# A change to a kernel

A Trainium2 kernel in raw Bass for eight cores. Each change is traced through the code before it is run; then its result is given, and at the end why.

## The inputs

From the reference program:

~~~python
kernel_name = 'mk_prb_d1_jaxref_1024_da5eb3'
def setup_inputs(seed: int = 0):
    np.random.seed(seed)
    _w = jnp.asarray
    def _L0_attn_setup():
        import jax, jax.numpy as jnp
        import numpy as np
        import math
        B, T, E, H = (2, 2048, 1024, 16)
        D = E // H
        def _l2norm(t):
            n = jnp.linalg.norm(t, axis=-1, keepdims=True)
            return t / jnp.maximum(n, 1e-12)
        key = jax.random.key(seed)
        ks = jax.random.split(key, 8)
        s = 1.0 / math.sqrt(E)
        x = jax.random.normal(ks[0], (B, T, E), dtype=jnp.float32)
        Wq = jax.random.normal(ks[1], (E, E), dtype=jnp.float32) * s
        Wk = jax.random.normal(ks[2], (E, E), dtype=jnp.float32) * s
        Wv = jax.random.normal(ks[3], (E, E), dtype=jnp.float32) * s
        Wa = jax.random.normal(ks[4], (E, H), dtype=jnp.float32) * s
        Wg = jax.random.normal(ks[5], (E, E), dtype=jnp.float32) * s
        Wo = jax.random.normal(ks[6], (E, E), dtype=jnp.float32) * s
        A_log = jnp.linspace(0.0, math.log(16.0), H, dtype=jnp.float32)
        dt_bias = jnp.zeros((H,), dtype=jnp.float32)
        rms_w = jnp.ones((D,), dtype=jnp.float32)
        return {'x': x, 'Wq': Wq, 'Wk': Wk, 'Wv': Wv, 'Wa': Wa, 'Wg': Wg, 'Wo': Wo, 'A_log': A_log, 'dt_bias': dt_bias, 'rms_w': rms_w}
    _L0_attn_in = _L0_attn_setup()
    def _L0_ffn_setup():
        import jax, jax.numpy as jnp
        import numpy as np
        EPS = 1e-05
        def rmsnorm(x):
            var = jnp.mean(jnp.square(x), axis=-1, keepdims=True)
            return x * jax.lax.rsqrt(var + 1e-06)
        def activation_quant(x):
            scale = 127.0 / jnp.clip(jnp.max(jnp.abs(x), axis=-1, keepdims=True), EPS, None)
            return jnp.clip(jnp.round(x * scale), -128, 127) / scale
        def weight_quant(w):
            scale = 1.0 / jnp.clip(jnp.mean(jnp.abs(w)), EPS, None)
            return jnp.clip(jnp.round(w * scale), -1, 1) / scale
        def bitlinear(x, w, b):
            xn = rmsnorm(x)
            xq = xn + jax.lax.stop_gradient(activation_quant(xn) - xn)
            wq = w + jax.lax.stop_gradient(weight_quant(w) - w)
            return jnp.einsum('bsi,oi->bso', xq, wq) + b
        key = jax.random.key(seed)
        k1, k2, k3 = jax.random.split(key, 3)
        B, S, D, H = (4, 2048, 1024, 4096)
        x = jax.random.normal(k1, (B, S, D), dtype=jnp.float32)
        w1 = jax.random.normal(k2, (H, D), dtype=jnp.float32) * D ** (-0.5)
        b1 = jnp.zeros((H,), dtype=jnp.float32)
        w2 = jax.random.normal(k3, (D, H), dtype=jnp.float32) * H ** (-0.5)
        b2 = jnp.zeros((D,), dtype=jnp.float32)
        return {'x': x, 'w1': w1, 'b1': b1, 'w2': w2, 'b2': b2}
    _L0_ffn_in = _L0_ffn_setup()
    _d = {
        "L0_attn_x": _L0_attn_in["x"],
        "L0_attn_Wq": _L0_attn_in["Wq"],
        "L0_attn_Wk": _L0_attn_in["Wk"],
        "L0_attn_Wv": _L0_attn_in["Wv"],
        "L0_attn_Wa": _L0_attn_in["Wa"],
        "L0_attn_Wg": _L0_attn_in["Wg"],
        "L0_attn_Wo": _L0_attn_in["Wo"],
        "L0_attn_A_log": _L0_attn_in["A_log"],
        "L0_attn_dt_bias": _L0_attn_in["dt_bias"],
        "L0_attn_rms_w": _L0_attn_in["rms_w"],
        "L0_ffn_w1": _L0_ffn_in["w1"],
        "L0_ffn_b1": _L0_ffn_in["b1"],
        "L0_ffn_w2": _L0_ffn_in["w2"],
        "L0_ffn_b2": _L0_ffn_in["b2"],
    }
    _x0 = _d["L0_attn_x"]
    _d["L0_attn_x"] = jax.random.normal(jax.random.fold_in(jax.random.key(seed), 1), (8, 4096, 1024), dtype=_x0.dtype)
    del _x0
    return _d
~~~

## The kernel

This version passes the check below. Parts that the changes do not touch are left out, as marked.

~~~python
import contextlib
import numpy as np
import ml_dtypes
import concourse.bass as bass
import concourse.mybir as mybir
from concourse.alu_op_type import AluOpType
from concourse.bass_utils import run_bass_kernel_spmd
F32 = mybir.dt.float32
BF16 = mybir.dt.bfloat16
I8 = mybir.dt.int8
I32 = mybir.dt.int32
F8 = mybir.dt.float8e4
AF = mybir.ActivationFunctionType
AX = mybir.AxisListType.X
OP = AluOpType
T, C, NCH, E, H, D, FF = 4096, 128, 32, 1024, 16, 64, 4096
NEG = -3.0e38
class Chain:
    def __init__(self, sem):
        self.sem = sem
        self.n = 0
    def on(self, inst, by=1):
        inst.then_inc(self.sem, by)
        self.n += by
def build_program():
    nc = bass.Bass("TRN2", target_bir_lowering=False,
                   detect_race_conditions=False)
    dx = nc.dram_tensor("x", [T, E], F32, kind="ExternalInput").ap()
    dWq = nc.dram_tensor("Wq", [E, E], F32, kind="ExternalInput").ap()
    dWk = nc.dram_tensor("Wk", [E, E], F32, kind="ExternalInput").ap()
    dWv = nc.dram_tensor("Wv", [E, E], F32, kind="ExternalInput").ap()
    dWg = nc.dram_tensor("Wg", [E, E], F32, kind="ExternalInput").ap()
    dWo = nc.dram_tensor("Wo", [E, E], F32, kind="ExternalInput").ap()
    dWa = nc.dram_tensor("Wa", [E, H], F32, kind="ExternalInput").ap()
    dAlog = nc.dram_tensor("A_log", [1, H], F32, kind="ExternalInput").ap()
    dDtb = nc.dram_tensor("dt_bias", [1, H], F32, kind="ExternalInput").ap()
    dRms = nc.dram_tensor("rms_w", [D, 1], F32, kind="ExternalInput").ap()
    dW1t = nc.dram_tensor("w1t", [E, FF], F32, kind="ExternalInput").ap()
    dW2t = nc.dram_tensor("w2t", [FF, E], F32, kind="ExternalInput").ap()
    dB1 = nc.dram_tensor("b1", [1, FF], F32, kind="ExternalInput").ap()
    dB2 = nc.dram_tensor("b2", [1, E], F32, kind="ExternalInput").ap()
    dTri = nc.dram_tensor("tri", [128, 128], F32, kind="ExternalInput").ap()
    dMsk = nc.dram_tensor("maskneg", [128, 128], BF16, kind="ExternalInput").ap()
    dBlkh = nc.dram_tensor("blkh", [128, 128], BF16, kind="ExternalInput").ap()
    dBlkht = nc.dram_tensor("blkht", [16, 1024], BF16, kind="ExternalInput").ap()
    dIdb = nc.dram_tensor("identb", [128, 128], BF16, kind="ExternalInput").ap()
    dIdf = nc.dram_tensor("identf", [128, 128], F32, kind="ExternalInput").ap()
    dOnp = nc.dram_tensor("onespar", [128, 2], BF16, kind="ExternalInput").ap()
    dOne1 = nc.dram_tensor("ones1", [1, 128], F32, kind="ExternalInput").ap()
    dOnec = nc.dram_tensor("onescol", [128, 1], F32, kind="ExternalInput").ap()
    dy = nc.dram_tensor("y", [T, E], F32, kind="ExternalOutput").ap()
    sXq = nc.dram_tensor("scr_xq", [T, E], BF16).ap()
    sAtt = nc.dram_tensor("scr_att", [T, E], BF16).ap()
    sG = nc.dram_tensor("scr_g", [T, E], BF16).ap()
    sW1q = nc.dram_tensor("scr_w1q", [E, FF], F8).ap()
    sW2q = nc.dram_tensor("scr_w2q", [FF, E], F8).ap()
    es = contextlib.ExitStack()
    esA = contextlib.ExitStack()
    sb = lambda n, s, dt=F32: es.enter_context(nc.sbuf_tensor(n, s, dt))
    sbA = lambda n, s, dt=F32: esA.enter_context(nc.sbuf_tensor(n, s, dt))
    psA = lambda n, s, dt=F32: esA.enter_context(nc.psum_tensor(n, s, dt))
    sem = lambda n: es.enter_context(nc.semaphore(n))
    IDB = sb("IDB", [128, 128], BF16)
    WO = sb("WO", [128, 8192], BF16)
    SXI = sb("SXI", [128, NCH])
    NEAB = sb("NEAB", [128, 16])
    coln = ["swc1", "swc1i", "swc2", "swc2i", "tt1", "tt2", "wtot"]
    COL = {n: sb("c_" + n, [128, 1]) for n in coln}
# ... lines 69 to 71 left out
    ACOL = [{n: sb("ac%d_%s" % (p, n), [128, 1]) for n in acoln}
# ... lines 73 to 77 left out
    DUMP = sbA("DUMP", [128, FF], BF16)
    TRI = sbA("TRI", [128, 128])
    MSKN = sbA("MSKN", [128, 128], BF16)
    BLKH = sbA("BLKH", [128, 128], BF16)
    BLKHT = sbA("BLKHT", [16, 1024], BF16)
    IDF = sbA("IDF", [128, 128])
    ONP = sbA("ONP", [128, 2], BF16)
    ONE1 = sbA("ONE1", [1, 128])
    ONEC = sbA("ONEC", [128, 1])
    ALOG = sbA("ALOG", [1, 16])
    DTB = sbA("DTB", [1, 16])
    RMSC = sbA("RMSC", [128, 1])
    WQ = sbA("WQ", [128, 8192], BF16)
    WK = sbA("WK", [128, 8192], BF16)
    WV = sbA("WV", [128, 8192], BF16)
    WG = sbA("WG", [128, 8192], BF16)
    WAB = sbA("WAB", [128, 128], BF16)
    WSTG = sbA("WSTG0", [128, E])
    WST = sbA("WST", [128, FF // 2])
    WQP = sbA("WQP", [128, FF // 2], I8)
    WQT = sbA("WQT", [128, FF // 2], F8)
    WABS = sbA("WABS", [128, 32])
    XCH = sbA("XCH0", [128, E])
    XN32P = [sbA("XN32_%d" % i, [128, E]) for i in range(2)]
    TRND = sbA("TRND", [128, E])
    XQI5 = sbA("XQI5", [128, 512], I32)
    XNF = sbA("XNF", [128, E], BF16)
    XQB = [sbA("XQB%d" % i, [128, E], BF16) for i in range(2)]
    QF = sbA("QF", [128, E], BF16)
    QSQ = sbA("QSQ", [128, E], BF16)
    QTF = sbA("QTF", [128, E], BF16)
    QTH = sbA("QTH", [128, E], BF16)
    KB = sbA("KB", [128, E], BF16)
    KHI = sbA("KHI", [128, E], BF16)
    KSQ = sbA("KSQ", [128, E], BF16)
    KHF = sbA("KHF", [128, E], BF16)
    KHT = sbA("KHT", [128, E], BF16)
    VB = sbA("VB", [128, E], BF16)
    GB = [sbA("GB%d" % i, [128, E], BF16) for i in range(2)]
    ATB = [sbA("ATB%d" % i, [128, E], BF16) for i in range(2)]
    EUW = sbA("EUW", [128, E])
    EBF = [sbA("EBF%d" % i, [128, 128], BF16) for i in range(4)]
    PBF = [sbA("PBF%d" % i, [128, 128], BF16) for i in range(4)]
    MSB = sbA("MSB", [64, E])
    MS128 = sbA("MS128", [128, E], BF16)
    MTMP = sbA("MTMP", [64, E])
    LA = sbA("LA", [128, 16])
    CUMT = sbA("CUMT", [128, 16])
    CUMF = sbA("CUMF", [16, 128])
    WNT = sbA("WNT", [128, 16])
    WNF = sbA("WNF", [16, 128])
    UFM = sbA("UFM", [16, 128])
    EUS = sbA("EUS", [16, 128])
    EWS = sbA("EWS", [16, 128])
    EUHI = sbA("EUHI", [16, 128], BF16)
    EULO = sbA("EULO", [16, 128], BF16)
    EWHI = sbA("EWHI", [16, 128], BF16)
    EWLO = sbA("EWLO", [16, 128], BF16)
    T16A = sbA("T16A", [16, 128])
    T16B = sbA("T16B", [16, 128])
    UFLAT = sbA("UFLAT", [1, 2048])
    EGROW = sbA("EGROW", [1, 16])
    GROW = sbA("GROW", [1, 16])
    EGC = sbA("EGC", [64, 16])
    SATT = sbA("SATT", [128, 16])
    NSA = sbA("NSA", [128, 16])
    PQS = psA("PQS", [128, 1024])
    PK = psA("PK", [128, 1024])
    PVG = psA("PVG", [128, 1024])
    PSM = psA("PSM", [128, 512])
    PSM2 = psA("PSM2", [128, 512])
    esA.close()
    sbB = lambda n, s, dt=F32: es.enter_context(nc.sbuf_tensor(n, s, dt))
    psB = lambda n, s, dt=F32: es.enter_context(nc.psum_tensor(n, s, dt))
    W1Q = sbB("W1Q", [128, 8 * FF], F8)
    W2Q = sbB("W2Q", [128, 32 * E], F8)
    B1BC = sbB("B1BC", [128, FF])
    B2BC = sbB("B2BC", [128, E])
    HG = sbB("HG", [128, FF])
    HQI = [sbB("HQI%d" % i, [128, FF], I8) for i in range(2)]
    HQB = [sbB("HQB%d" % i, [128, E], BF16) for i in range(2)]
    HQF = [sbB("HQF%d" % i, [128, E], BF16) for i in range(2)]
    XQF = [sbB("XQF%d" % i, [128, 8, 128], BF16) for i in range(2)]
    ATBB = [sbB("ATBB%d" % i, [128, E], BF16) for i in range(2)]
    GBB = [sbB("GBB%d" % i, [128, E], BF16) for i in range(2)]
    XRES = [sbB("XRES%d" % i, [128, E]) for i in range(2)]
    TH = sbB("TH", [128, E])
    GT2 = sbB("GT2", [128, E], BF16)
    ATG = sbB("ATG", [128, E], BF16)
    ATGF = sbB("ATGF", [128, E], BF16)
    XB = sbB("XB", [128, E])
    RES = sbB("RES", [128, E])
    YOUT = [sbB("YOUT%d" % i, [128, E]) for i in range(2)]
    DUMPB = sbB("DUMPB", [128, E], BF16)
    A1ALL = sbB("A1ALL", [128, NCH])
    HMX = sbB("HMX", [128, 4])
    HSS = [sbB("HSS%d" % i, [128, 4]) for i in range(2)]
    bcoln = ["mxh", "ssh", "m2h", "sqm", "r2h", "smx", "rm2", "t1", "t2"]
    BCOL = {n: sbB("b_" + n, [128, 1]) for n in bcoln}
    QS2 = [sbB("QS2_%d" % i, [128, 1]) for i in range(2)]
    A2 = [sbB("A2_%d" % i, [128, 1]) for i in range(2)]
    PH = [psB("PH%d" % i, [128, 512]) for i in range(2)]
    PY = psB("PY", [128, 1024])
    PYW = psB("PYW", [128, 1024])
    PT = [psB("PT%d" % i, [128, 1024], BF16) for i in range(2)]
    d_const, d_bias = sem("d_const"), sem("d_bias")
    d_stg, d_wst, d_x = sem("d_stg"), sem("d_wst"), sem("d_x")
    d_sxq = [sem("d_sxq0"), sem("d_sxq1")]
    d_sg = [sem("d_sg0"), sem("d_sg1")]
    d_satt = [sem("d_satt0"), sem("d_satt1")]
    d_grow, d_uflat, d_ms = sem("d_grow"), sem("d_uflat"), sem("d_ms")
# ... lines 189 to 234 left out
    s_gl = sem("s_gl")
    s_hsq, s_hmax = sem("s_hsq"), sem("s_hmax")
    s_bch, s_m2h, s_sqm, s_qs2, s_a2 = (sem("s_bch"), sem("s_m2h"), sem("s_sqm"),
                                        sem("s_qs2"), sem("s_a2"))
    s_hqi = sem("s_hqi")
    s_hqb = sem("s_hqb")
    s_pt = sem("s_pt")
    s_hqfa, s_hqfd = sem("s_hqfa"), sem("s_hqfd")
    s_th, s_gt2, s_atg, s_atgf, s_pyw, s_xb, s_res = (
        sem("s_th"), sem("s_gt2"), sem("s_atg"), sem("s_atgf"), sem("s_pyw"),
        sem("s_xb"), sem("s_res"))
    s_py = sem("s_py")
    s_yout = sem("s_yout")
    consts = [(TRI[:], dTri), (MSKN[:], dMsk), (BLKH[:], dBlkh),
              (BLKHT[:], dBlkht), (IDB[:], dIdb), (IDF[:], dIdf),
              (ONP[:], dOnp), (ONE1[:], dOne1), (ONEC[:], dOnec),
              (ALOG[:], dAlog), (DTB[:], dDtb),
              (RMSC[0:64, :], dRms), (RMSC[64:128, :], dRms)]
    NCONST = 16 * len(consts)
    W4 = [(dWk, WK), (dWq, WQ), (dWv, WV), (dWg, WG)]
    def pieces(c):
        if c < 8:
            return [("abs", 0, 2 * c + j) for j in range(2)]
        if c < 16:
            return [("quant", 0, 2 * (c - 8) + j) for j in range(2)]
        if c < 24:
            return [("abs", 1, 4 * (c - 16) + j) for j in range(4)]
        return [("quant", 1, 4 * (c - 24) + j) for j in range(4)]
    def wpiece(which, idx, src):
        if which == 0:
            i, hh = idx // 2, idx % 2
            return src[i * 128:(i + 1) * 128, hh * 2048:(hh + 1) * 2048], 2048
        return src[idx * 128:(idx + 1) * 128, :], 1024
    NABS = [0, 16, 32]
    def sp(e):
# ... lines 270 to 287 left out
        def load_x(c):
            if c:
                e.wait_ge(s_xss, c)
                e.wait_ge(s_trnd, c)
            e.dma_start(out=XCH[:], in_=dx[c * C:(c + 1) * C, :]).then_inc(d_x, 16)
        load_x(0)
        wdone = 0
        for c in range(NCH):
            if c + 1 < NCH:
                load_x(c + 1)
            for kind, which, idx in pieces(c):
                src = dW1t if which == 0 else dW2t
                if kind == "abs":
                    if wdone:
                        if idx == 0 and which == 1:
                            e.wait_ge(s_wqp, 16)
                        elif idx:
                            e.wait_ge(s_wabs, NABS[which] + idx)
                else:
                    if idx == 0:
                        e.wait_ge(s_wabs, 16 if which == 0 else 48)
                    else:
                        e.wait_ge(s_wqp, (0 if which == 0 else 16) + idx)
                sl, cw = wpiece(which, idx, src)
                e.dma_start(out=WST[:, 0:cw], in_=sl).then_inc(d_wst, 16)
# ... lines 313 to 322 left out
        for i in range(8):
            e.dma_start(out=W1Q[:, i * FF:(i + 1) * FF],
                        in_=sW1q[i * 128:(i + 1) * 128, :]).then_inc(d_w1, 16)
        def load_b(c):
            p = c % 2
            if c >= 2:
                e.wait_ge(s_ph, 8 * (c - 1))
            e.dma_start_transpose(out=XQF[p][:], in_=sXq[c * C:(c + 1) * C, :]).then_inc(d_xqf[p], 16)
            if c >= 2:
                e.wait_ge(s_gt2, c - 1)
            e.dma_start(out=GBB[p][:], in_=sG[c * C:(c + 1) * C, :]).then_inc(d_gbb[p], 16)
            if c >= 2:
                e.wait_ge(s_atg, c - 1)
            e.dma_start(out=ATBB[p][:], in_=sAtt[c * C:(c + 1) * C, :]).then_inc(d_atb[p], 16)
            if c >= 2:
                e.wait_ge(s_xb, c - 1)
            e.dma_start(out=XRES[p][:], in_=dx[c * C:(c + 1) * C, :]).then_inc(d_xres[p], 16)
        load_b(0)
        e.dma_start(out=B1BC[:], in_=dB1.broadcast_to([128, FF])).then_inc(d_bias, 16)
        e.dma_start(out=B2BC[:], in_=dB2.broadcast_to([128, E])).then_inc(d_bias, 16)
        for i in range(32):
            e.dma_start(out=W2Q[:, i * E:(i + 1) * E],
                        in_=sW2q[i * 128:(i + 1) * 128, :]).then_inc(d_w2, 16)
        for c in range(NCH + 1):
            if c + 1 < NCH:
                load_b(c + 1)
            if c >= 1:
                b = c - 1
                e.wait_ge(s_yout, b + 1)
                e.dma_start(out=dy[b * C:(b + 1) * C, :], in_=YOUT[b % 2][:]).then_inc(d_y[b % 2], 16)
        e.wait_ge(d_y[0], 16 * (NCH // 2))
        e.wait_ge(d_y[1], 16 * (NCH // 2))
    def pool(e):
        def store_xq(c):
            e.wait_ge(s_xq, c + 1)
            e.dma_start(out=sXq[c * C:(c + 1) * C, :], in_=XQB[c % 2][:]).then_inc(d_sxq[c % 2], 16)
        store_xq(0)
        wq = 0
        for c in range(NCH):
# ... lines 362 to 377 left out
            for kind, which, idx in pieces(c):
                if kind == "quant":
                    wq += 1
                    dst, cw = wpiece(which, idx, sW1q if which == 0 else sW2q)
                    e.wait_ge(s_wqp, wq)
                    e.dma_start(out=dst, in_=WQT[:, 0:cw]).then_inc(d_swq, 16)
        e.wait_ge(d_bias, 32)
        for c in range(NCH):
            e.wait_ge(d_xres[c % 2], 16 * (c // 2 + 1))
            if c:
                e.wait_ge(s_res, c)
            e.tensor_add(XB[:], XRES[c % 2][:], B2BC[:]).then_inc(s_xb, 1)
    def pe(e):
        e.wait_ge(d_const, NCONST)
# ... lines 392 to 396 left out
        for c in range(NCH):
# ... lines 398 to 407 left out
            if c:
                e.wait_ge(s_ebf, 16 * c)
            for kt in range(8):
                e.matmul(PSM[:, 32:48], XNF[:, kt * 128:(kt + 1) * 128],
                         WAB[:, kt * 16:(kt + 1) * 16], start=(kt == 0), stop=False)
            e.matmul(PSM[:, 32:48], ONE1[:], DTB[:], start=False, stop=True).then_inc(s_pwa, 1)
            if c:
                e.wait_ge(s_ms, c)
            for mm in range(8):
                for kt in range(8):
                    m = e.matmul(PK[:, mm * 128:(mm + 1) * 128],
                                 WK[:, kt * E + mm * 128: kt * E + (mm + 1) * 128],
                                 XNF[:, kt * 128:(kt + 1) * 128],
                                 start=(kt == 0), stop=(kt == 7))
            m.then_inc(s_pk, 1)
            for mm in range(8):
                for kt in range(8):
                    m = e.matmul(PQS[:, mm * 128:(mm + 1) * 128],
                                 WQ[:, kt * E + mm * 128: kt * E + (mm + 1) * 128],
                                 XNF[:, kt * 128:(kt + 1) * 128],
                                 start=(kt == 0), stop=(kt == 7))
            m.then_inc(s_pq, 1)
            if c:
                e.wait_ge(s_ao, c)
            for ns in range(2):
                for kt in range(8):
                    m = e.matmul(PVG[:, ns * 512:(ns + 1) * 512],
                                 XNF[:, kt * 128:(kt + 1) * 128],
                                 WV[:, kt * E + ns * 512: kt * E + (ns + 1) * 512],
                                 start=(kt == 0), stop=(kt == 7))
            m.then_inc(s_pv, 1)
            e.wait_ge(s_vb, c + 1)
            for ns in range(2):
                for kt in range(8):
                    m = e.matmul(PVG[:, ns * 512:(ns + 1) * 512],
                                 XNF[:, kt * 128:(kt + 1) * 128],
# ... lines 444 to 488 left out
            for i in range(8):
                m = e.transpose(PSM2.bitcast(BF16)[:, i * 128:(i + 1) * 128],
                                KHF[:, i * 128:(i + 1) * 128], IDB[:])
            m.then_inc(s_pkht, 1)
            e.wait_ge(s_kht, c + 1)
# ... lines 494 to 499 left out
            for r in range(2):
                if r:
                    e.wait_ge(s_pbf, 16 * c + 8)
                for s_ in range(8):
                    h = 8 * r + s_
                    f = h // 2
                    if h % 2 == 0:
                        m = e.matmul(PQS[:, s_ * 128:(s_ + 1) * 128],
                                     KB[0:64, f * 128:(f + 1) * 128],
                                     QF[0:64, f * 128:(f + 1) * 128],
                                     start=True, stop=True)
                    else:
                        m = e.matmul(PQS[:, s_ * 128:(s_ + 1) * 128],
                                     KHI[:, f * 128:(f + 1) * 128],
# ... lines 514 to 516 left out
                for b4 in range(2):
                    h0 = 8 * r + 4 * b4
                    PU = PSM if b4 == 0 else PSM2
                    if r:
                        e.wait_ge(s_ebf, 16 * c + 4 * b4 + 4)
                    for j in range(4):
                        h = h0 + j
                        e.matmul(PU[:, j * 128:(j + 1) * 128], ONE1[:],
                                 UFLAT[0:1, h * 128:(h + 1) * 128],
                                 start=True, stop=False)
                        m = e.matmul(PU[:, j * 128:(j + 1) * 128], IDB[:], MSKN[:],
                                     start=False, stop=True)
                    m.then_inc(s_pdec, 1)
                    e.wait_ge(s_pbf, 16 * c + h0 + 4)
                    for j in range(4):
# ... lines 532 to 535 left out
                        if h % 2 == 0:
                            e.matmul(PVG[:, h * 64:(h + 1) * 64],
                                     QTF[0:64, f * 128:(f + 1) * 128],
                                     MS128[0:64, h * 64:(h + 1) * 64],
                                     start=False, stop=True)
                        else:
                            e.matmul(PVG[:, h * 64:(h + 1) * 64],
                                     QTH[:, f * 128:(f + 1) * 128],
# ... lines 544 to 549 left out
            if c in (8, 24):
                w = 0 if c == 8 else 1
                e.wait_ge(s_wtot, w + 1)
                e.matmul(PSM[0:1, 496:497], COL["wtot"][:], ONEC[:],
# ... lines 554 to 563 left out
        e.wait_ge(d_w1, 16 * 8)
        def hidden(c, os):
            n = 8 * c + os
            if n >= 2:
                e.wait_ge(s_hb, n - 1)
            for kt in range(8):
                m = e.matmul(PH[os % 2][:], XQF[c % 2][:, kt, :],
                             W1Q[:, kt * FF + os * 512: kt * FF + (os + 1) * 512],
                             start=(kt == 0), stop=(kt == 7))
            m.then_inc(s_ph, 1)
        def bank(b, k):
            return PT[(5 * b + k) % 2]
        def turn_quarter(b, q, k):
            e.wait_ge(s_hqb, 4 * b + q + 1)
            for i in range(8):
                m = e.transpose(bank(b, k)[:, i * 128:(i + 1) * 128],
                                HQB[q % 2][:, i * 128:(i + 1) * 128], IDB[:])
            m.then_inc(s_pt, 1)
        def quarter(b, q):
            if q % 2 == 0:
                e.wait_ge(s_hqfa, 2 * b + q // 2 + 1)
            else:
                e.wait_ge(s_hqfd, 2 * b + q // 2 + 1)
            for i in range(8):
                kt = q * 8 + i
                for ns in range(2):
                    m = e.matmul(PY[:, ns * 512:(ns + 1) * 512],
                                 HQF[q % 2][:, i * 128:(i + 1) * 128],
                                 W2Q[:, kt * E + ns * 512: kt * E + (ns + 1) * 512],
                                 start=(kt == 0), stop=(kt == 31))
            m.then_inc(s_py, 1)
        for c in range(NCH + 1):
            b = c - 1
            if c < NCH:
                e.wait_ge(d_xqf[c % 2], 16 * (c // 2 + 1))
                for os in range(6):
                    hidden(c, os)
            if b >= 0:
                if b:
                    e.wait_ge(s_hqfd, 2 * b)
                    e.wait_ge(s_hqfa, 2 * b)
                turn_quarter(b, 0, 0)
            if c < NCH:
                hidden(c, 6)
            if b >= 0:
                e.wait_ge(s_atg, b + 1)
                for i in range(8):
                    m = e.transpose(bank(b, 1)[:, i * 128:(i + 1) * 128],
                                    ATG[:, i * 128:(i + 1) * 128], IDB[:])
                m.then_inc(s_pt, 1)
            if c < NCH:
                hidden(c, 7)
            if b >= 0:
                if b == 0:
                    e.wait_ge(d_w2, 16 * 32)
                e.wait_ge(s_hqfa, 2 * b + 1)
                turn_quarter(b, 1, 2)
                if b:
                    e.wait_ge(s_yout, b)
                quarter(b, 0)
                e.wait_ge(s_atgf, b + 1)
                turn_quarter(b, 2, 3)
                quarter(b, 1)
                e.wait_ge(s_hqfd, 2 * b + 1)
                turn_quarter(b, 3, 4)
                quarter(b, 2)
                if b:
                    e.wait_ge(s_res, b)
                for kt in range(8):
                    for ns in range(2):
                        m = e.matmul(PYW[:, ns * 512:(ns + 1) * 512],
                                     ATGF[:, kt * 128:(kt + 1) * 128],
                                     WO[:, kt * E + ns * 512: kt * E + (ns + 1) * 512],
                                     start=(kt == 0), stop=(kt == 7))
                m.then_inc(s_pyw, 1)
                quarter(b, 3)
    def dve(e):
        ch = Chain(s_vch)
        def step(inst):
            ch.on(inst)
        def own():
            e.wait_ge(s_vch, ch.n)
# ... lines 646 to 743 left out
        for c in range(NCH):
# ... lines 745 to 854 left out
            if c in (8, 24):
                w = 0 if c == 8 else 1
                e.wait_ge(s_wabs, 16 if w == 0 else 48)
                e.tensor_reduce(out=COL["wtot"][:], in_=WABS[:, 0:(16 if w == 0 else 32)],
                                axis=AX, op=OP.add).then_inc(s_wtot, 1)
                e.wait_ge(s_pwtot, w + 1)
                e.tensor_scalar(out=COL["tt2"][0:1, :], in0=PSM[0:1, 496:497],
                                scalar1=1.0 / (E * FF), scalar2=1e-5, op0=OP.mult,
                                op1=OP.max).then_inc(s_wmean, 1)
                e.wait_ge(s_pwmean, w + 1)
                si, so = ("swc1i", "swc1") if w == 0 else ("swc2i", "swc2")
                step(e.tensor_copy(out=COL[si][:], in_=PSM[:, 497:498]))
                own()
                e.reciprocal(out=COL[so][:], in_=COL[si][:]).then_inc(s_swc, 1)
            for kind, which, idx in pieces(c):
                if kind == "quant":
                    wq += 1
                    _, cw = wpiece(which, idx, dW1t if which == 0 else dW2t)
                    e.wait_ge(s_wqi, wq)
                    e.tensor_scalar(out=WST[:, 0:cw], in0=WQP[:, 0:cw],
# ... lines 875 to 896 left out
        e.wait_ge(d_bias, 32)
        def bias(c, os):
            n = 8 * c + os
            e.wait_ge(s_ph, n + 1)
            if c and os % 2 == 0:
                e.wait_ge(s_hqi, 4 * (c - 1) + os // 2 + 1)
            e.scalar_tensor_tensor(out=HG[:, os * 512:(os + 1) * 512], in0=PH[os % 2][:],
                                   scalar=A1ALL[:, c:c + 1],
                                   in1=B1BC[:, os * 512:(os + 1) * 512],
                                   op0=OP.mult, op1=OP.add).then_inc(s_hb, 1)
        def largest(c, pr):
            e.wait_ge(s_gl, 4 * c + pr + 1)
            e.reduce_max(out=HMX[:, pr:pr + 1], in_=HG[:, pr * 1024:(pr + 1) * 1024],
                         axis=AX, apply_absolute_value=True).then_inc(s_hmax, 1)
        SETS = (0, 2, 3, 4)
        def cast(b, q):
            n = 4 * b + q
            e.wait_ge(s_hqi, n + 1)
            if q >= 2:
                e.wait_ge(s_pt, 5 * b + SETS[q - 2] + 1)
            elif b:
                e.wait_ge(s_pt, 5 * (b - 1) + SETS[q + 2] + 1)
            e.tensor_copy(out=HQB[q % 2][:],
                          in_=HQI[b % 2][:, q * 1024:(q + 1) * 1024]).then_inc(s_hqb, 1)
        def evac_quarter(b, q):
            e.wait_ge(s_pt, 5 * b + SETS[q] + 1)
            if q == 3:
                e.wait_ge(s_py, 4 * b + 2)
            elif b:
                e.wait_ge(s_py, 4 * b)
            e.tensor_copy(out=HQF[1][:], in_=PT[(5 * b + SETS[q]) % 2][:]).then_inc(s_hqfd, 1)
        def gate(b):
            e.wait_ge(s_th, b + 1)
            e.wait_ge(d_gbb[b % 2], 16 * (b // 2 + 1))
            if b:
                e.wait_ge(s_atg, b)
            e.scalar_tensor_tensor(out=GT2[:], in0=TH[:], scalar=1.0, in1=GBB[b % 2][:],
                                   op0=OP.add, op1=OP.mult).then_inc(s_gt2, 1)
            e.wait_ge(s_gt2, b + 1)
            e.wait_ge(d_atb[b % 2], 16 * (b // 2 + 1))
            if b:
                e.wait_ge(s_pt, 5 * (b - 1) + 2)
            e.tensor_mul(ATG[:], ATBB[b % 2][:], GT2[:]).then_inc(s_atg, 1)
        def evac_att(b):
            e.wait_ge(s_pt, 5 * b + 2)
            if b:
                e.wait_ge(s_pyw, b)
            e.tensor_copy(out=ATGF[:], in_=PT[(5 * b + 1) % 2][:]).then_inc(s_atgf, 1)
        def scales(c):
            p = c % 2
            e.wait_ge(s_hmax, 4 * c + 4)
            bch.on(e.reduce_max(out=col["mxh"], in_=HMX[:], axis=AX))
            e.wait_ge(s_hsq, 4 * c + 4)
            bch.on(e.reduce_sum(out=col["ssh"], in_=HSS[p][:], axis=AX))
            e.wait_ge(s_bch, bch.n)
            e.tensor_scalar(out=col["m2h"], in0=col["ssh"], scalar1=1.0 / FF,
                            scalar2=1e-6, op0=OP.mult, op1=OP.add).then_inc(s_m2h, 1)
            e.wait_ge(s_sqm, c + 1)
            bch.on(e.reciprocal(out=col["r2h"], in_=col["sqm"]))
            e.wait_ge(s_bch, bch.n)
            bch.on(e.tensor_scalar(out=col["t1"], in0=col["mxh"], scalar1=col["r2h"],
                                   scalar2=1e-5, op0=OP.mult, op1=OP.max))
            e.wait_ge(s_bch, bch.n)
            bch.on(e.reciprocal(out=col["rm2"], in_=col["t1"]))
            e.wait_ge(s_bch, bch.n)
            if c:
                e.wait_ge(s_hqi, 4 * (c - 1))
            e.tensor_scalar(out=QS2[p][:], in0=col["rm2"], scalar1=col["r2h"],
                            scalar2=127.0, op0=OP.mult, op1=OP.mult).then_inc(s_qs2, 1)
            if c:
                e.wait_ge(s_yout, c - 1)
            e.tensor_scalar(out=A2[p][:], in0=col["t1"], scalar1=1.0 / 127.0,
                            scalar2=COL["swc2i"][:], op0=OP.mult, op1=OP.mult).then_inc(s_a2, 1)
        def finish(b):
            e.wait_ge(s_pyw, b + 1)
            e.wait_ge(s_xb, b + 1)
            if b:
                e.wait_ge(s_yout, b)
            e.tensor_add(RES[:], PYW[:], XB[:]).then_inc(s_res, 1)
            e.wait_ge(s_py, 4 * b + 4)
            e.wait_ge(s_res, b + 1)
            e.wait_ge(s_a2, b + 1)
            if b >= 2:
                e.wait_ge(d_y[b % 2], 16 * (b // 2))
            e.scalar_tensor_tensor(out=YOUT[b % 2][:], in0=PY[:], scalar=A2[b % 2][:],
                                   in1=RES[:], op0=OP.mult, op1=OP.add).then_inc(s_yout, 1)
        for c in range(NCH + 1):
            b = c - 1
            first, last = c == 0, c == NCH
            if not last:
                if c:
                    e.wait_ge(s_bch, bch.n)
                bias(c, 0)
            if not first:
                cast(b, 0)
            if not last:
                bias(c, 1)
            if not first:
                cast(b, 1)
            if not last:
                bias(c, 2)
                largest(c, 0)
                bias(c, 3)
            if not first:
                gate(b)
            if not last:
                bias(c, 4)
                largest(c, 1)
                bias(c, 5)
                bias(c, 6)
                largest(c, 2)
            if not first:
                evac_att(b)
            if not last:
                bias(c, 7)
            if not first:
                cast(b, 2)
                evac_quarter(b, 1)
            if not last:
                largest(c, 3)
            if not first:
                cast(b, 3)
            if not last:
                scales(c)
            if not first:
                evac_quarter(b, 3)
                finish(b)
    def act(e):
        e.wait_ge(s_tt1, 1)
        for i in range(8):
            e.wait_ge(d_stg, 16 * (40 + i + 1))
            e.activation(out=WO[:, i * E:(i + 1) * E], in_=WSTG[:], func=AF.Copy,
# ... lines 1029 to 1051 left out
        for c in range(NCH):
# ... lines 1053 to 1055 left out
            if c:
                e.wait_ge(s_pg, c)
            e.copy(out=XNF[:], in_=PQS[:]).then_inc(s_xnf, 1)
            e.wait_ge(s_pwa, c + 1)
            if c:
# ... lines 1061 to 1101 left out
            if c:
                e.wait_ge(s_khf, c)
            e.copy(out=EUW[:], in_=PVG[:]).then_inc(s_eu, 1)
            e.wait_ge(s_pew, c + 1)
            e.wait_ge(s_qt, c + 1)
            e.copy(out=EUW[:], in_=PVG[:]).then_inc(s_ew, 1)
            e.wait_ge(s_wnt, c + 1)
            for r in range(2):
                for b4 in range(2):
                    h0 = 8 * r + 4 * b4
                    PU = PSM if b4 == 0 else PSM2
# ... lines 1113 to 1129 left out
            for kind, which, idx in pieces(c):
                wd += 1
                _, cw = wpiece(which, idx, dW1t if which == 0 else dW2t)
                e.wait_ge(d_wst, 16 * wd)
                if kind == "abs":
# ... lines 1135 to 1140 left out
                    wabs += 1
                else:
                    e.wait_ge(s_swc, which + 1)
                    if wq:
                        e.wait_ge(d_swq, 16 * wq)
                    e.activation(out=WQP[:, 0:cw], in_=WST[:, 0:cw],
                                 func=AF.Copy,
                                 scale=COL["swc1" if which == 0 else "swc2"][:]).then_inc(s_wqi, 1)
                    wq += 1
        e.wait_ge(s_satt, NCH)
# ... lines 1151 to 1154 left out
        def gelu(c, pr):
            n = 4 * c + pr
            e.wait_ge(s_hb, 8 * c + 2 * pr + 2)
            sl = slice(pr * 1024, (pr + 1) * 1024)
            e.activation(out=HG[:, sl], in_=HG[:, sl], func=AF.Gelu).then_inc(s_gl, 1)
            e.wait_ge(s_gl, n + 1)
            if c >= 2:
                e.wait_ge(s_m2h, c - 1)
            if n:
                e.wait_ge(s_hsq, n)
            e.activation(out=DUMPB[:], in_=HG[:, sl], func=AF.Square,
                         accum_out=HSS[c % 2][:, pr:pr + 1]).then_inc(s_hsq, 1)
        def evac_quarter(b, q):
            k = 0 if q == 0 else 3
            e.wait_ge(s_pt, 5 * b + k + 1)
            if q == 2:
                e.wait_ge(s_py, 4 * b + 1)
            elif b:
                e.wait_ge(s_py, 4 * b - 1)
            e.copy(out=HQF[0][:], in_=PT[(5 * b + k) % 2][:]).then_inc(s_hqfa, 1)
        def quant(c, q):
            e.wait_ge(s_qs2, c + 1)
            e.wait_ge(s_hmax, 4 * c + q + 1)
            e.wait_ge(s_hsq, 4 * c + q + 1)
            if c >= 2:
                e.wait_ge(s_hqb, 4 * (c - 2) + q + 1)
            e.activation(out=HQI[c % 2][:, q * 1024:(q + 1) * 1024],
                         in_=HG[:, q * 1024:(q + 1) * 1024], func=AF.Copy,
                         scale=QS2[c % 2][:]).then_inc(s_hqi, 1)
        for c in range(NCH + 1):
            b = c - 1
            first, last = c == 0, c == NCH
            if not last:
                gelu(c, 0)
            if not first:
                e.wait_ge(d_gbb[b % 2], 16 * (b // 2 + 1))
                if b:
                    e.wait_ge(s_gt2, b)
                e.activation(out=TH[:], in_=GBB[b % 2][:], func=AF.Tanh,
                             scale=0.5).then_inc(s_th, 1)
            if not last:
                gelu(c, 1)
                gelu(c, 2)
            if not first:
                evac_quarter(b, 0)
            if not last:
                gelu(c, 3)
            if not first:
                evac_quarter(b, 2)
            if not last:
                e.wait_ge(s_m2h, c + 1)
                e.activation(out=BCOL["sqm"][:], in_=BCOL["m2h"][:],
                             func=AF.Sqrt).then_inc(s_sqm, 1)
                for q in range(4):
                    quant(c, q)
    with es, nc.Block() as block:
# ... lines 1211 to 1214 left out
        block.sync(sp)
    return nc
_NC_CACHE = None
def kernel(L0_attn_x, L0_attn_Wq, L0_attn_Wk, L0_attn_Wv, L0_attn_Wa,
# ... lines 1219 to 1222 left out
    B = x.shape[0]
# ... lines 1224 to 1240 left out
    base = {
# ... lines 1242 to 1247 left out
        "w2t": f32(np.asarray(L0_ffn_w2).T),
        "b1": f32(L0_ffn_b1).reshape(1, FF),
        "b2": f32(L0_ffn_b2).reshape(1, E),
        "tri": tri, "maskneg": bf16c(maskneg), "blkh": bf16c(blkh),
# ... lines 1252 to 1263 left out
    if _NC_CACHE is None:
        _NC_CACHE = build_program()
    res = run_bass_kernel_spmd(_NC_CACHE, in_maps, core_ids=list(range(B)))
    return np.stack([np.asarray(r["y"], dtype=np.float32)
                     for r in res.results])
~~~

## The check

Each version is built for the chip and then run in the instruction-level simulator with its race detector on. The run must end, and the outputs must be finite and agree with the reference within bounds. A version can fail by a data race, a semaphore race, a deadlock, NaN or inf, wrong values, a read of memory that it has not written, or a refusal by the build. The simulator fills memory that was never written with NaN and refuses most reads of bytes that still belong to an earlier tile.

## Change 1, to the kernel above

~~~diff
--- before.py
+++ after.py
@@ -155,8 +155,8 @@
     B2BC = sbB("B2BC", [128, E])
     HG = sbB("HG", [128, FF])
     HQI = [sbB("HQI%d" % i, [128, FF], I8) for i in range(2)]
-    HQB = [sbB("HQB%d" % i, [128, E], BF16) for i in range(2)]
-    HQF = [sbB("HQF%d" % i, [128, E], BF16) for i in range(2)]
+    HQB = sbB("HQB", [128, FF], BF16)
+    HQF = sbB("HQF", [128, 32, 128], BF16)
     XQF = [sbB("XQF%d" % i, [128, 8, 128], BF16) for i in range(2)]
     ATBB = [sbB("ATBB%d" % i, [128, E], BF16) for i in range(2)]
     GBB = [sbB("GBB%d" % i, [128, E], BF16) for i in range(2)]
@@ -164,7 +164,7 @@
     TH = sbB("TH", [128, E])
     GT2 = sbB("GT2", [128, E], BF16)
     ATG = sbB("ATG", [128, E], BF16)
-    ATGF = sbB("ATGF", [128, E], BF16)
+    ATGF = sbB("ATGF", [128, 8, 128], BF16)
     XB = sbB("XB", [128, E])
     RES = sbB("RES", [128, E])
     YOUT = [sbB("YOUT%d" % i, [128, E]) for i in range(2)]
@@ -179,7 +179,6 @@
     PH = [psB("PH%d" % i, [128, 512]) for i in range(2)]
     PY = psB("PY", [128, 1024])
     PYW = psB("PYW", [128, 1024])
-    PT = [psB("PT%d" % i, [128, 1024], BF16) for i in range(2)]
     d_const, d_bias = sem("d_const"), sem("d_bias")
     d_stg, d_wst, d_x = sem("d_stg"), sem("d_wst"), sem("d_x")
     d_sxq = [sem("d_sxq0"), sem("d_sxq1")]
@@ -238,10 +237,10 @@
                                         sem("s_qs2"), sem("s_a2"))
     s_hqi = sem("s_hqi")
     s_hqb = sem("s_hqb")
-    s_pt = sem("s_pt")
-    s_hqfa, s_hqfd = sem("s_hqfa"), sem("s_hqfd")
-    s_th, s_gt2, s_atg, s_atgf, s_pyw, s_xb, s_res = (
-        sem("s_th"), sem("s_gt2"), sem("s_atg"), sem("s_atgf"), sem("s_pyw"),
+    d_hqf = sem("d_hqf")
+    d_atgf = sem("d_atgf")
+    s_th, s_gt2, s_atg, s_pyw, s_xb, s_res = (
+        sem("s_th"), sem("s_gt2"), sem("s_atg"), sem("s_pyw"),
         sem("s_xb"), sem("s_res"))
     s_py = sem("s_py")
     s_yout = sem("s_yout")
@@ -344,6 +343,18 @@
             e.dma_start(out=W2Q[:, i * E:(i + 1) * E],
                         in_=sW2q[i * 128:(i + 1) * 128, :]).then_inc(d_w2, 16)
         for c in range(NCH + 1):
+            if c >= 1:
+                b = c - 1
+                for q in range(4):
+                    e.wait_ge(s_hqb, 4 * b + q + 1)
+                    if b:
+                        e.wait_ge(s_py, 4 * (b - 1) + q + 1)
+                    e.dma_start_transpose(out=HQF[:, q * 8:(q + 1) * 8, :],
+                                          in_=HQB[:, q * 1024:(q + 1) * 1024]).then_inc(d_hqf, 16)
+                e.wait_ge(s_atg, b + 1)
+                if b:
+                    e.wait_ge(s_pyw, b)
+                e.dma_start_transpose(out=ATGF[:], in_=ATG[:]).then_inc(d_atgf, 16)
             if c + 1 < NCH:
                 load_b(c + 1)
             if c >= 1:
@@ -571,24 +582,13 @@
                              W1Q[:, kt * FF + os * 512: kt * FF + (os + 1) * 512],
                              start=(kt == 0), stop=(kt == 7))
             m.then_inc(s_ph, 1)
-        def bank(b, k):
-            return PT[(5 * b + k) % 2]
-        def turn_quarter(b, q, k):
-            e.wait_ge(s_hqb, 4 * b + q + 1)
-            for i in range(8):
-                m = e.transpose(bank(b, k)[:, i * 128:(i + 1) * 128],
-                                HQB[q % 2][:, i * 128:(i + 1) * 128], IDB[:])
-            m.then_inc(s_pt, 1)
         def quarter(b, q):
-            if q % 2 == 0:
-                e.wait_ge(s_hqfa, 2 * b + q // 2 + 1)
-            else:
-                e.wait_ge(s_hqfd, 2 * b + q // 2 + 1)
+            e.wait_ge(d_hqf, 16 * (4 * b + q + 1))
             for i in range(8):
                 kt = q * 8 + i
                 for ns in range(2):
                     m = e.matmul(PY[:, ns * 512:(ns + 1) * 512],
-                                 HQF[q % 2][:, i * 128:(i + 1) * 128],
+                                 HQF[:, kt, :],
                                  W2Q[:, kt * E + ns * 512: kt * E + (ns + 1) * 512],
                                  start=(kt == 0), stop=(kt == 31))
             m.then_inc(s_py, 1)
@@ -596,43 +596,23 @@
             b = c - 1
             if c < NCH:
                 e.wait_ge(d_xqf[c % 2], 16 * (c // 2 + 1))
-                for os in range(6):
+                for os in range(8):
                     hidden(c, os)
-            if b >= 0:
-                if b:
-                    e.wait_ge(s_hqfd, 2 * b)
-                    e.wait_ge(s_hqfa, 2 * b)
-                turn_quarter(b, 0, 0)
-            if c < NCH:
-                hidden(c, 6)
-            if b >= 0:
-                e.wait_ge(s_atg, b + 1)
-                for i in range(8):
-                    m = e.transpose(bank(b, 1)[:, i * 128:(i + 1) * 128],
-                                    ATG[:, i * 128:(i + 1) * 128], IDB[:])
-                m.then_inc(s_pt, 1)
-            if c < NCH:
-                hidden(c, 7)
             if b >= 0:
                 if b == 0:
                     e.wait_ge(d_w2, 16 * 32)
-                e.wait_ge(s_hqfa, 2 * b + 1)
-                turn_quarter(b, 1, 2)
                 if b:
                     e.wait_ge(s_yout, b)
                 quarter(b, 0)
-                e.wait_ge(s_atgf, b + 1)
-                turn_quarter(b, 2, 3)
                 quarter(b, 1)
-                e.wait_ge(s_hqfd, 2 * b + 1)
-                turn_quarter(b, 3, 4)
                 quarter(b, 2)
                 if b:
                     e.wait_ge(s_res, b)
+                e.wait_ge(d_atgf, 16 * (b + 1))
                 for kt in range(8):
                     for ns in range(2):
                         m = e.matmul(PYW[:, ns * 512:(ns + 1) * 512],
-                                     ATGF[:, kt * 128:(kt + 1) * 128],
+                                     ATGF[:, kt, :],
                                      WO[:, kt * E + ns * 512: kt * E + (ns + 1) * 512],
                                      start=(kt == 0), stop=(kt == 7))
                 m.then_inc(s_pyw, 1)
@@ -908,23 +888,13 @@
             e.wait_ge(s_gl, 4 * c + pr + 1)
             e.reduce_max(out=HMX[:, pr:pr + 1], in_=HG[:, pr * 1024:(pr + 1) * 1024],
                          axis=AX, apply_absolute_value=True).then_inc(s_hmax, 1)
-        SETS = (0, 2, 3, 4)
         def cast(b, q):
             n = 4 * b + q
             e.wait_ge(s_hqi, n + 1)
-            if q >= 2:
-                e.wait_ge(s_pt, 5 * b + SETS[q - 2] + 1)
-            elif b:
-                e.wait_ge(s_pt, 5 * (b - 1) + SETS[q + 2] + 1)
-            e.tensor_copy(out=HQB[q % 2][:],
+            if b:
+                e.wait_ge(d_hqf, 16 * (4 * (b - 1) + q + 1))
+            e.tensor_copy(out=HQB[:, q * 1024:(q + 1) * 1024],
                           in_=HQI[b % 2][:, q * 1024:(q + 1) * 1024]).then_inc(s_hqb, 1)
-        def evac_quarter(b, q):
-            e.wait_ge(s_pt, 5 * b + SETS[q] + 1)
-            if q == 3:
-                e.wait_ge(s_py, 4 * b + 2)
-            elif b:
-                e.wait_ge(s_py, 4 * b)
-            e.tensor_copy(out=HQF[1][:], in_=PT[(5 * b + SETS[q]) % 2][:]).then_inc(s_hqfd, 1)
         def gate(b):
             e.wait_ge(s_th, b + 1)
             e.wait_ge(d_gbb[b % 2], 16 * (b // 2 + 1))
@@ -935,13 +905,8 @@
             e.wait_ge(s_gt2, b + 1)
             e.wait_ge(d_atb[b % 2], 16 * (b // 2 + 1))
             if b:
-                e.wait_ge(s_pt, 5 * (b - 1) + 2)
+                e.wait_ge(d_atgf, 16 * b)
             e.tensor_mul(ATG[:], ATBB[b % 2][:], GT2[:]).then_inc(s_atg, 1)
-        def evac_att(b):
-            e.wait_ge(s_pt, 5 * b + 2)
-            if b:
-                e.wait_ge(s_pyw, b)
-            e.tensor_copy(out=ATGF[:], in_=PT[(5 * b + 1) % 2][:]).then_inc(s_atgf, 1)
         def scales(c):
             p = c % 2
             e.wait_ge(s_hmax, 4 * c + 4)
@@ -995,9 +960,13 @@
                 cast(b, 1)
             if not last:
                 bias(c, 2)
+            if not first:
+                cast(b, 2)
+            if not last:
                 largest(c, 0)
                 bias(c, 3)
             if not first:
+                cast(b, 3)
                 gate(b)
             if not last:
                 bias(c, 4)
@@ -1005,21 +974,12 @@
                 bias(c, 5)
                 bias(c, 6)
                 largest(c, 2)
-            if not first:
-                evac_att(b)
             if not last:
                 bias(c, 7)
-            if not first:
-                cast(b, 2)
-                evac_quarter(b, 1)
-            if not last:
                 largest(c, 3)
-            if not first:
-                cast(b, 3)
             if not last:
                 scales(c)
             if not first:
-                evac_quarter(b, 3)
                 finish(b)
     def act(e):
         e.wait_ge(s_tt1, 1)
@@ -1164,14 +1124,6 @@
                 e.wait_ge(s_hsq, n)
             e.activation(out=DUMPB[:], in_=HG[:, sl], func=AF.Square,
                          accum_out=HSS[c % 2][:, pr:pr + 1]).then_inc(s_hsq, 1)
-        def evac_quarter(b, q):
-            k = 0 if q == 0 else 3
-            e.wait_ge(s_pt, 5 * b + k + 1)
-            if q == 2:
-                e.wait_ge(s_py, 4 * b + 1)
-            elif b:
-                e.wait_ge(s_py, 4 * b - 1)
-            e.copy(out=HQF[0][:], in_=PT[(5 * b + k) % 2][:]).then_inc(s_hqfa, 1)
         def quant(c, q):
             e.wait_ge(s_qs2, c + 1)
             e.wait_ge(s_hmax, 4 * c + q + 1)
@@ -1195,13 +1147,7 @@
             if not last:
                 gelu(c, 1)
                 gelu(c, 2)
-            if not first:
-                evac_quarter(b, 0)
-            if not last:
                 gelu(c, 3)
-            if not first:
-                evac_quarter(b, 2)
-            if not last:
                 e.wait_ge(s_m2h, c + 1)
                 e.activation(out=BCOL["sqm"][:], in_=BCOL["m2h"][:],
                              func=AF.Sqrt).then_inc(s_sqm, 1)
~~~

### Trace

**Step 1. Hunks.**
- HQB: two [128, 1024] become one [128, 4096] BF16. HQF: two [128, 1024] become one [128, 32, 128]. ATGF becomes [128, 8, 128].
- PT (two PSUM banks) removed.
- s_pt, s_hqfa, s_hqfd, s_atgf removed; d_hqf and d_atgf added, one semaphore each.
- sp: four HQB to HQF transposing DMAs and one ATG to ATGF per block, placed ahead of `load_b(c + 1)`.
- pe: transposes removed; `quarter` waits on d_hqf, and the WO product on d_atgf; eight `hidden` calls run together.
- dve: `cast` and `gate` wait on the DMA semaphores; both evacuations removed; casts 2 and 3 move earlier.
- act: both quarter evacuations removed.

**Step 2. Space.** HQB grows from 4096 to 8192 bytes per partition, and HQF likewise, so phase B grows by 8192. Phase B's named large buffers total 176128, and WO with IDB add 16640: 192768 plus small columns. The Trainium skill's SBUF page gives about 208 KiB usable, 212992 bytes. It fits. Phase B addresses after HQB shift over phase A buffers; the waits that guard the hand-over lie partly in omitted lines (313 to 322), so nothing is concluded from them.

**Step 3. Operands.** `e.dma_start_transpose(out=HQF[:, q * 8:(q + 1) * 8, :], in_=HQB[:, q * 1024:(q + 1) * 1024])` reads [128, 1024] BF16 and writes [128, 8, 128] in SBUF. It is on sp, a hardware-generated queue; the dtype is 2 bytes, and partitions are a multiple of 16. The result is HQF[p, j, t] = HQB[t, 128j + p], so `HQF[:, kt, :]` with kt = 8q + i is contraction by tokens, as lhsT needs. W2Q block kt matches. ATGF is alike with WO. Values are right.

**Step 4. Do two transposing streams overlap?** In phase B the XQF, HQF and ATGF transposes are all issued by sp, one stream as the DMA page defines it. The printed ACT and Pool phase B code issues no transpose. Closed by the issuing engine.

**Step 5. Can sp's new position deadlock?** At c = 0 sp issues load_b(1) only. At c = 1, b = 0: it waits s_hqb 1 to 4. DVE at c = 1 runs bias(1,0), needing s_ph 9, from hidden(1,0), needing d_xqf[1] = 16 from load_b(1), already issued. The casts need s_hqi 1 to 4 from quant(0). largest(1,0) sits between casts 2 and 3 and needs s_gl 5, from gelu(1,0), needing s_hb 10, given by bias(1,1). Cast 3 and gate(0) follow, so s_atg reaches 1.

sp then loads block 2: s_ph 8, s_gt2 1, s_atg 1, s_xb 1 are all met. s_yout 1 comes from finish(0), which needs s_py 4 and s_pyw 1; PE's waits are d_hqf 16 to 64, d_w2 and d_atgf 16, all issued earlier. At c = 17, b = 16: cast(16, q) needs d_hqf 16(60 + q + 1), from sp's iteration 16; the transpose needs s_py 60 + q + 1, from PE's iteration 16. At c = 32, `load_b` is skipped, and the sequence ends with both d_y waits at 256. No cycle.

**Step 6. Are HQF, ATGF and ATG reuses guarded?** The q transpose of block b waits `s_py, 4 * (b - 1) + q + 1`, so block b - 1's matmuls on those eight slices are complete. ATGF waits s_pyw b. `gate` waits d_atgf 16b before overwriting ATG. d_atgf has one DMA in flight: the next needs s_atg b + 2, which gate issues only after d_atgf 16(b + 1). That chain orders its increments.

**Step 7. Does d_hqf have the same chain?** Trace b = 0. Transpose q = 0 is issued after s_hqb 1. Transpose q = 1 is issued after s_hqb 2, which cast(0,1) raises once s_hqi 2 holds; with b = 0 that cast waits on no DMA. Nothing on sp waits on d_hqf between the two. Hence q = 0 and q = 1 can both be in flight, and q = 2 and 3 too, all adding 16 to d_hqf.

PE meanwhile waits `d_hqf, 16 * (4 * b + q + 1)`: 16, then 32, 48, 64. The value 16 is meant to say that q = 0 has landed. The DMA page states that each transfer's increment is made by separate engines, that completion is not FIFO per issuing engine, and that with two DMAs sharing a semaphore a threshold for the first can be passed by the second's early increments. So 16 can be reached by a mixture of q = 0 and q = 1.

**Step 8. Does an indirect wait close it?** For b = 16, s_hqb 65 and 66 come from cast(16,0) and cast(16,1), which wait for d_hqf 976 and 992: transposes of block 15, not block 16. The s_py waits on sp concern block 15 too. No line orders block 16's q = 0 completion before q = 1's issue. The DVE thresholds 16(4(b - 1) + q + 1) inherit the same doubt, though by the time they run finish(b - 1) has waited s_py 4b, after PE's wait for 16 * 4b, the full total. Issuance of block b's transposes needs casts of b, but cast(b,0) is after that total. So only PE's intermediate waits at q = 0, 1, 2 stay exposed: 16, 32, 48 within each group.

**Step 9. Comparison with other DMA counters.** d_xqf, d_gbb, d_atb, d_xres, d_y and d_sxq are parity pairs, and d_w1, d_w2, d_bias are waited only at their totals. WST is one buffer whose next load waits for its consumer. d_hqf is the printed counter with several DMAs concurrently open and intermediate thresholds waited.

**Step 10. Remaining places.** HG: bias(c, even) still waits s_hqi, and quant waits s_hmax and s_hsq. HQI reuse still waits s_hqb 4(c - 2) + q + 1. PY is rewritten after s_yout b, PYW after s_res b. TH waits s_gt2. The removed PT waits guarded only removed buffers, HQB and ATG, which have replacements. These close.

**Step 11. Forecast.** Values, space and progress hold on the printed lines. The outstanding fault is d_hqf: PE's thresholds 16, 32 and 48 can be met by different increments, present at the first block. A data race on HQF is its consequence, with the semaphore fault met first. The doubt is whether the simulator treats transposes on one queue as completing in order. A semaphore race is forecast.

Verdict before the run: it fails with a semaphore race (chance of passing: 30 in 100).

### Result

The version failed with a semaphore race.

~~~text
SemaphoreRace: PE (I-12432) waits for semaphore $232 d_hqf >= 16, which can be met by SP (I-31345) (incremented it to 16) and also by SP (I-31351) (incremented it to 64): on hardware the wait may pass after either.
~~~

## Trying a fix

Step 7 found it: PE's d_hqf >= 16 can be met by SP I-31345 (to 16) or I-31351 (to 64), the first and likely fourth transposes. A repair must order each increment after the previous transfer's full count; a wait on sp does so without another semaphore.

~~~diff
--- before.py
+++ after.py
@@ -350,4 +350,5 @@
                     if b:
                         e.wait_ge(s_py, 4 * (b - 1) + q + 1)
+                    e.wait_ge(d_hqf, 16 * (4 * b + q))
                     e.dma_start_transpose(out=HQF[:, q * 8:(q + 1) * 8, :],
                                           in_=HQB[:, q * 1024:(q + 1) * 1024]).then_inc(d_hqf, 16)
~~~

Before each HQF transpose sp waits for all earlier ones, so increments beyond 16, 32 or 48 come after the counted ones, for PE's and DVE's waits alike. The new wait needs only DMAs already issued, so it adds no cycle and no space. The risk is a second fault in the hand-over to the shifted phase B buffers, whose waits partly lie in left-out lines; it weighs moderately. Chance of passing: 84 in 100.

The patched version passed the check.

The run confirms that one wait on sp clears the message, and no second fault showed in the simulator; it was not run on a chip. The patch cures the fault but adds more order than needed: it gives up the overlap of HQF transposes. "A repair must order each increment after the previous transfer's full count" is too strong: a semaphore per quarter, waited on by PE and `cast`, would also do. The forecast's risk in the hand-over guessed at left-out lines.

## Why change 1 failed

The deciding rule is the Trainium skill's DMA page: completion is not FIFO per issuing engine, and when in-flight DMAs share a semaphore, a later one's early engine counts can fill an earlier threshold. Before the change, ACT and DVE filled `HQF` and raised s_hqfa and s_hqfd by 1 per finished copy. By the same page a chip could be harmed: `HQF[:, kt, :]` could be read before the first quarter has landed (not run).

The trace in hindsight. Steps 7 and 8 decided it and hold: the first found no d_hqf wait on sp between the transposes, and the second checked that neither the casts (976 and 992 at b = 16) nor the s_py waits supply that order; both numbers recount correctly. The result settles the doubt left in step 11: the checker does not take transposes on one queue as completing in order. The patched version keeps the SBUF-to-SBUF transposes, sp's issue order and both single semaphores, so in the simulator its pass supports steps 3, 5 and 6. Step 2 left the phase hand-over open, because its waits lie partly in left-out lines.

To carry over. When engine transposes become several DMAs that count on one semaphore, check whether an intermediate threshold is waited on while later DMAs on it may already be in flight; issue order on one queue does not make that threshold mean the first transfer has landed.
